# A change to a kernel

A Trainium2 kernel in raw Bass. Each change is traced through the code before it is run; then its result is given, and at the end why.

## The inputs

From the reference program:

~~~python
kernel_name = 'mk_early_fusion_d4_tok_img256_r4_555438'
~~~

The reference program's inputs, by name, type and shape:

~~~text
x: float32 [4, 1, 128, 512]
txt: float32 [4, 512, 64]
L0_tok_W: float32 [64, 64]
L0_tok_b: float32 [64]
L0_tok_pos_embed: float32 [1, 1024, 64]
L0_attn_Wq: float32 [64, 64]
L0_attn_bq: float32 [64]
L0_attn_Wk: float32 [64, 64]
L0_attn_bk: float32 [64]
L0_attn_Wv: float32 [64, 64]
L0_attn_bv: float32 [64]
L0_ffn_Wr: float32 [64, 8]
L0_ffn_br: float32 [8]
L0_ffn_W1: float32 [8, 64, 128]
L0_ffn_b1: float32 [8, 128]
L0_ffn_W2: float32 [8, 128, 64]
L0_ffn_b2: float32 [8, 64]
L0_ffn_gamma: float32 [64]
L0_ffn_beta: float32 [64]
L1_attn_w_qkv: float32 [192, 64]
L1_attn_b_qkv: float32 [192]
L1_attn_w_proj: float32 [64, 64]
L1_attn_b_proj: float32 [64]
L1_ffn_route_id: int32 [64]
L1_ffn_Wi: float32 [128, 64]
L1_ffn_bi: float32 [128]
L1_ffn_Wr: float32 [2, 16, 128, 128]
L1_ffn_br: float32 [2, 16, 128]
L1_ffn_Ws: float32 [2, 1, 128, 128]
L1_ffn_bs: float32 [2, 1, 128]
L1_ffn_Wo: float32 [64, 128]
L1_ffn_bo: float32 [64]
L2_attn_W: float32 [64, 64]
L2_attn_b: float32 [64]
L2_ffn_router_w: float32 [32, 64]
L2_ffn_router_b: float32 [32]
L2_ffn_W1: float32 [32, 64, 16]
L2_ffn_b1: float32 [32, 16]
L2_ffn_W2: float32 [32, 16, 64]
L2_ffn_b2: float32 [32, 64]
L3_attn_ln_gamma: float32 [64]
L3_attn_ln_beta: float32 [64]
L3_attn_Wq: float32 [64, 64]
L3_attn_bq: float32 [64]
L3_attn_Wk: float32 [64, 64]
L3_attn_bk: float32 [64]
L3_attn_Wv: float32 [64, 64]
L3_attn_bv: float32 [64]
L3_attn_Wpos: float32 [64, 64]
L3_attn_u_bias: float32 [4, 16]
L3_attn_v_bias: float32 [4, 16]
L3_attn_Wout: float32 [64, 64]
L3_attn_bout: float32 [64]
L3_ffn_ln1_w: float32 [64]
L3_ffn_ln2_w: float32 [64]
L3_ffn_wq: float32 [64, 64]
L3_ffn_wk: float32 [32, 64]
L3_ffn_wv: float32 [32, 64]
L3_ffn_wo: float32 [64, 64]
L3_ffn_router_w: float32 [8, 64]
L3_ffn_w1: float32 [8, 170, 64]
L3_ffn_w2: float32 [8, 64, 170]
L3_ffn_w3: float32 [8, 170, 64]
~~~

## The kernel

This version passes the check below. Parts that the changes do not touch are left out, as marked.

~~~python
import concourse.bass as bass
from concourse import mybir
from contextlib import ExitStack
import numpy as np
F32 = mybir.dt.float32
I32 = mybir.dt.int32
F32R = mybir.dt.float32r
BF16 = mybir.dt.bfloat16
ALU = mybir.AluOpType
ACT = mybir.ActivationFunctionType
AX = mybir.AxisListType
B, D, P = 4, 64, 128
NP_, NT = 1024, 512
S = NP_ + NT
T = S // P
TP = NP_ // P
NB = S // 512
# ... lines 18 to 23 left out
HEADS, DH = 4, 16
# ... lines 25 to 36 left out
SIGNALS = {
    "embed": {"weights_spread": 2, "rstd_ready": 2, "xt_copied": 3, "emb_psum": 1, "xt_psum": 3, "stack_psum": 6, "high_ready": 6, "low_ready": 6,
        "v_psum": 2, "vec_step": 13, "var_ready": 2, "normed": 1},
    "attn0": {"strips_ready": 12, "strips_copied": 12, "probs_ready": 24, "rows_summed": 12, "pt_by_act": 24, "scores_ready": 12, "pt_psum": 36, "ctx_ready": 12,
        "max_ready": 12, "pt_by_vec": 12, "vec_step": 12, "ctx_copied": 12},
    "mean0": {"rstd_ready": 2, "mean_psum": 1, "logit_psum": 1, "vec_step": 12, "var_ready": 2, "normed": 1,
        "mean_ready": 1},
    "route0": {"exp_out": 3, "vec_step": 33, "exp_in": 3},
    "moe0": {"rstd_ready": 4, "xt_copied": 3, "hid_ready": 6, "xt_psum": 3, "hid_psum": 6, "out_psum": 2,
        "vec_step": 43, "var_ready": 4, "normed": 1, "weights_ready": 1},
    "qkv1": {"weights_spread": 4, "rstd_ready": 2, "xt_copied": 3, "high_ready": 12, "xt_psum": 3, "stack_psum": 12,
        "v_psum": 2, "vec_step": 12, "var_ready": 2, "normed": 1, "low_ready": 12},
    "attn1": {"strips_ready": 24, "strips_copied": 24, "probs_ready": 48, "rows_summed": 24, "pt_by_act": 48, "scores_ready": 24, "pt_psum": 72, "ctx_ready": 24,
        "max_ready": 24, "pt_by_vec": 24, "vec_step": 24, "ctx_copied": 24},
    "moe1": {"rstd_ready": 2, "xt_copied": 6, "hid_ready": 3, "expert_ready": 8, "xt_psum": 6, "proj_psum": 2,
        "hid_psum": 3, "expert_psum": 8, "out_psum": 2, "bias_ready": 1, "vec_step": 15, "var_ready": 2, "normed": 1},
    "sim2": {"pool_step": 1, "rstd_ready": 3, "xt_copied": 6, "xt_psum": 6, "v_psum": 2, "vec_step": 17,
        "var_ready": 3, "normed": 2, "square_psum": 1},
    "attn2": {"moments_psum": 2, "deviation": 1, "var_ready": 1, "row_copied": 12, "counted": 60, "thresholds_ready": 16, "probs_ready": 12,
        "scores_ready": 12, "unsure_summed": 12, "pt_psum": 12, "pt_by_act": 12, "pt_by_vec": 7, "strips_ready": 12, "strips_copied": 12,
        "ctx_ready": 12, "vec_step": 222, "unsure_ready": 12, "sparse_ready": 12, "ctx_copied": 12},
    "moe2": {"rstd_ready": 2, "xt_copied": 6, "hid_ready": 12, "xt_psum": 6, "logit_psum": 1, "hid_psum": 12,
        "out_psum": 2, "vec_step": 18, "var_ready": 2, "normed": 2},
    "rel3a": {"pool_step": 8, "upper_cleared": 1, "rstd_ready": 4, "rot_used": 6, "xt_copied": 3, "qv_ready": 6,
        "content_ready": 6, "xt_psum": 3, "v_psum": 2, "q_psum": 6, "k_psum": 6, "rot_psum": 6, "vec_step": 27,
        "bias_ready": 1, "var_ready": 4, "normed": 1, "v_copied": 1, "k_copied": 6, "rot_ready": 6},
    "attn3a": {"strips_ready": 24, "strips_copied": 24, "queries_alone": 24, "probs_ready": 48, "rows_summed": 24, "pt_by_act": 48, "scores_ready": 24, "side_ready": 24,
        "pt_psum": 72, "ctx_ready": 24, "vec_step": 48, "side_read": 24, "max_ready": 24, "pt_by_vec": 24,
        "ctx_copied": 24},
    "rel3b": {"pool_step": 6, "rot_used": 6, "qv_ready": 6, "content_ready": 6, "q_psum": 6, "k_psum": 6,
        "rot_psum": 6, "k_copied": 6, "rot_ready": 6},
    "attn3b": {"strips_ready": 24, "strips_copied": 24, "queries_alone": 24, "probs_ready": 48, "rows_summed": 24, "pt_by_act": 48, "scores_ready": 24, "side_ready": 24,
        "pt_psum": 72, "ctx_ready": 24, "vec_step": 48, "side_read": 24, "max_ready": 24, "pt_by_vec": 24,
        "ctx_copied": 24},
# ... lines 71 to 79 stand in the diff
}
def const_layout():
    return [
        ("ident", P, P), ("mask_low", P, P), ("mask_line", P, P + 1),
        ("mean", P, P), ("half", P, 2 * T), ("iota8", P, 8), ("iota32", P, 32),
        ("tok_w", 65, D), ("pos", P, TP * D),
        ("q0", 65, D), ("k0", 65, D), ("v0", 65, D),
        ("wr0", 65, E0), ("w1_0", 65, E0 * F0), ("w2_0", P, E0 * D), ("b2_0", P, E0 * D), ("gamma0", P, D), ("beta0", P, D),
        ("q1", 65, D), ("k1", 65, D), ("v1", 65, D), ("proj1", 65, D),
        ("wi1", 65, HID1), ("ws1", P, 2 * HID1), ("bs1", P, 2), ("wo1", P, D), ("bo1", P, D),
        ("w2a", 65, D), ("rw2", 65, E2), ("w1_2", P, C2 * P), ("w2_2", P, C2 * D), ("b2_2", P, D),
        ("gamma3", P, D), ("beta3", P, D), ("wq3", 64, HEADS * 80), ("bq3", 80, HEADS), ("uv3", 80, HEADS),
        ("v3", 65, D), ("wk3", 65, HEADS * DH), ("wpos3", DH, HEADS * 2 * D), ("wout3", 65, D),
        ("rot_c", 64, S), ("rot_s", 64, S),
        ("rms1", P, D), ("rms2", P, D), ("wo4", 64, D),
        ("rt4", 64, E3), ("w2_4", HC3, E3 * 2 * D), ("w1_4", P, E3 * 2 * HC3), ("w3_4", P, E3 * 2 * HC3),
# ... lines 96 to 98 left out
CONST_AT = {}
# ... lines 100 to 106 left out
class Ledger:
# ... lines 108 to 115 left out
    def before(self, phase, name):
        phases = self.phases(phase)
        return sum(SIGNALS[p].get(name, 0) for p in phases[:phases.index(phase)])
# ... lines 119 to 132 left out
class Phase:
    def __init__(self, ledger, name):
        self.led, self.name, self.mine = ledger, name, {}
    def mark(self, name):
        self.mine[name] = self.mine.get(name, 0) + 1
        seen = self.led.seen.setdefault(self.name, {})
        seen[name] = seen.get(name, 0) + 1
        return self.led.sems[name], 1
    def after(self, name, k):
        return self.led.sems[name], self.led.before(self.name, name) + k
    def own(self, name):
        return self.after(name, self.mine[name])
# ... lines 145 to 147 left out
PLAN = [
    ["embed", "attn0", "mean0"],
    ["route0"],
    ["moe0", "qkv1", "attn1", "moe1", "sim2", "attn2", "moe2", "rel3a", "attn3a", "rel3b", "attn3b",
     "rope4", "attn4", "moe4"],
# ... lines 153 to 156 left out
def build(nc, consts, patches, txt, route, w_route, pe_low, pe_up, out):
    with ExitStack() as ctx:
# ... lines 159 to 168 left out
        ctxt = sb("ctxt", [P, T, D])
# ... lines 170 to 183 left out
        big = sb("big", [P, 4 * S])
        setup_in = big
        rope_t = sb("rope_t", [P, 2, T, DH])
        w_qkv4 = sb("w_qkv4", [P, P])
        row_max = sb("row_max", [P, NB, 16])
        ident_b = sb("ident_b", [P, P], BF16)
        future_b = sb("future_b", [P, P], BF16)
# ... lines 191 to 196 left out
        rinv = sb("rinv", [P, 48])
# ... lines 198 to 211 left out
        bias3 = sb("bias3", [80, HEADS])
# ... lines 213 to 215 left out
        ps = ctx.enter_context(nc.psum_tensor("ps", [P, 8, 512], F32))
        xp = qup[0:65, 0, 0:NP_]
        txt_in = qup[:, 1, 0:(T - TP) * D].rearrange("p (t d) -> p t d", d=D)
        prob = big[:, 0:2 * S].rearrange("p (s n) -> p s n", s=2)
        pt = big[:, 2 * S:4 * S].rearrange("p (s g n) -> p s g n", s=2, g=NB)
        hid = big[:, :].rearrange("p (c n) -> p c n", c=4)
        xt2 = qup[:, 0, :]
        xa = big[:, 0:S].rearrange("p (t n) -> p t n", n=P)
        work = qup[:, 0, :]
        twice = big[:, 0:2 * P].rearrange("p (w r d) -> p w r d", w=2, r=2)
        spread = big[:, 0:4 * P].rearrange("p (w h r d) -> p w h r d", w=2, h=2, r=4)
        sparse = work
        qt = qlo[:, 0, :]
        row_copy = (held[:, 0, :], held[:, 1, :], big[:, S:2 * S], big[:, 3 * S:4 * S], qlo[:, 1, :], qup[:, 1, :])
        qv = big[:, 0:2 * 512].rearrange("p (s n) -> p s n", s=2)
        rt1 = big[0:D, 1024:2048].rearrange("p (s n) -> p s n", s=2)
        rt2 = big[0:D, 2048:3072].rearrange("p (s n) -> p s n", s=2)
# ... lines 233 to 239 stand in the diff
        hh = big[0:HC3, 1024:1024 + 2048].rearrange("p (s c n) -> p s c n", s=2, c=2)
        moe_w = big[:, 4096:4096 + 512]
        xx = big[:, 4608:4608 + T * P].rearrange("p (t r d) -> p t r d", r=2, d=D)
        def K(name):
            rows, at, cols = CONST_AT[name]
            return cst[0:rows, at:at + cols]
        def W(name):
            _, at, cols = CONST_AT[name]
            return cst[:, at:at + cols]
        STACK_BANKS = (0, 1, 2, 3, 7)
        ident = K("ident")
        v4 = v[:, :, :].rearrange("p t (g d) -> p t g d", g=2)
        wsi = K("ws1").rearrange("p (l n) -> p l n", l=2)
        spare = ctxt[:, :, :].rearrange("p t d -> p (t d)")
        moments = spare[:, 0:D + 1]
        cur = spare[:, 80:80 + 2 * T].rearrange("p (k n) -> p k n", k=2)
# ... lines 256 to 279 left out
        def chain(ph, eng):
            def link(ins):
                ins.then_inc(*ph.mark("vec_step"))
                eng.wait_ge(*ph.own("vec_step"))
            return link
        def pool_chain(ph, pool):
            def link(ins):
                ins.then_inc(*ph.mark("pool_step"))
                pool.wait_ge(*ph.own("pool_step"))
            return link
        def bc(ap, shape):
            return ap.unsqueeze(2).to_broadcast(shape)
        def per_token(ap):
            return ap.unsqueeze(1).to_broadcast([P, T, D])
        def norm_vec(ph, dve, src, dst, n, centre=True, eps=LN_EPS):
            done = [0, 0]
            tiles_of = [slice(0, T // 2), slice(T // 2, T)]
            def in_turn(step):
                for k, t in enumerate(tiles_of):
                    if done[k]:
                        dve.wait_ge(*ph.after("vec_step", done[k]))
                    step(t).then_inc(*ph.mark("vec_step"))
                    done[k] = ph.mine["vec_step"]
# ... lines 303 to 312 left out
            for k, t in enumerate(tiles_of):
                dve.wait_ge(*ph.after("vec_step", done[k]))
                nc.vector.tensor_scalar(st[:, 3, t], st[:, 2, t], 1.0 / D, eps, ALU.mult, ALU.add)\
                    .then_inc(*ph.mark("var_ready"))
            for k, t in enumerate(tiles_of):
                dve.wait_ge(*ph.after("rstd_ready", 2 * n - 1 + k))
                nc.vector.tensor_tensor(dst[:, t, :], xc[:, t, :], each(st[:, 4, :], t), ALU.mult)\
                    .then_inc(*ph.mark("vec_step"))
            dve.wait_ge(*ph.own("vec_step"))
        def norm_pool(ph, pool, n):
            for k, t in enumerate((slice(0, T // 2), slice(T // 2, T))):
                pool.wait_ge(*ph.after("var_ready", 2 * n - 1 + k))
                nc.gpsimd.tensor_tensor(st[:, 4, t], st[:, 3, t], K("half")[:, t], ALU.pow).then_inc(*ph.mark("rstd_ready"))
                pool.wait_ge(*ph.own("rstd_ready"))
        def clear_upper(ph, pool):
            nc.gpsimd.memset(qlo[D:P, :, :], 0.0).then_inc(*ph.mark("pool_step"))
            pool.wait_ge(*ph.own("pool_step"))
        def ready_vec(ph, dve, name="normed"):
            nc.vector.tensor_copy(st[:, 15, 0:1], st[:, 4, 0:1]).then_inc(*ph.mark(name))
        def keep_clock(bank, n):
            for _ in range(n):
                nc.tensor.matmul(ps[:, bank, :], ident, K("pos"), start=True, stop=True)
        def transpose_pe(ph, src, banks, width=D):
            for t in range(T):
                ins = nc.tensor.transpose(ps[0:width, banks[t // 4], (t % 4) * P:(t % 4 + 1) * P], src[:, t, :], ident)
                if t % 4 == 3:
                    ins.then_inc(*ph.mark("xt_psum"))
        def transpose_act(ph, act, dst, banks, n0=0, width=D):
            for j in range(NB):
                act.wait_ge(*ph.after("xt_psum", n0 + j + 1))
                nc.scalar.copy(dst[0:width, 512 * j:512 * (j + 1)], ps[0:width, banks[j], :]).then_inc(*ph.mark("xt_copied"))
        def rows_pe(ph, w, src, banks, name, n=D):
# ... lines 345 to 353 left out
        def qkv_pe(ph, pe):
            keep_clock(1, 9)
# ... lines 356 to 358 left out
            for i, (w, j) in enumerate(qkv_blocks()):
# ... lines 360 to 363 left out
        def qkv_act(ph, act):
            transpose_act(ph, act, xt, [0, 1, 2])
            for i, (w, j) in enumerate(qkv_blocks()):
# ... lines 367 to 369 left out
        def qkv_vec(ph, dve):
            for i, (w, j) in enumerate(qkv_blocks()):
# ... lines 372 to 385 left out
        def stack_pool(ph, pool):
            for w, name in enumerate(("q1", "k1")):
                for hd in range(2):
                    nc.gpsimd.tensor_copy(spread[:, w, hd, :, :],
                                          W(name)[:, 32 * hd:32 * hd + 32].unsqueeze(1).to_broadcast([P, 4, 32]))\
                        .then_inc(*ph.mark("weights_spread"))
                    pool.wait_ge(*ph.own("weights_spread"))
        def stack_pe(ph, pe):
# ... lines 394 to 396 left out
            for i, (hd, j, w) in enumerate(stack_blocks()):
# ... lines 398 to 405 left out
        def stack_act(ph, act):
            transpose_act(ph, act, xt, [0, 1, 2])
            for i, (hd, j, w) in enumerate(stack_blocks()):
                act.wait_ge(*ph.after("stack_psum", i + 1))
                nc.scalar.activation((q_stack, k_stack)[w][:, hd, 512 * j:512 * (j + 1)].bitcast(F32R), ps[:, 3 + i % 5, :],
                                     ACT.Identity, scale=(float(32 ** -0.5), 1.0)[w]).then_inc(*ph.mark("high_ready"))
        def stack_vec(ph, dve):
            for i, (hd, j, w) in enumerate(stack_blocks()):
                dve.wait_ge(*ph.after("high_ready", i + 1))
                for a, b in (((64, 128),), ((32, 64), (96, 128)))[w]:
                    part = (q_stack, k_stack)[w][a:b, hd, 512 * j:512 * (j + 1)]
                    ins = nc.vector.scalar_tensor_tensor(part.bitcast(F32R), ps[a:b, 3 + i % 5, :],
                                                         (float(32 ** -0.5), 1.0)[w], part, ALU.mult, ALU.subtract)
# ... lines 419 to 426 left out
        def before_groups(kind, u):
            return sum(groups(kind, q) for _, q in units_of(kind)[:u])
# ... lines 429 to 432 left out
        def copied(kind, u, g):
            name = copier(kind, g)
            last = sum(copier(kind, i) == name for i in range(g + 1))
            return name, last + sum(copier(kind, i) == name for _, q in units_of(kind)[:u] for i in range(groups(kind, q)))
        def context_of(kind, hd):
            w = {"attn0": D, "attn1": 32, "attn2": D}.get(kind, DH)
# ... lines 439 to 443 left out
        def attn_pool(ph, pool, kind):
            for u, (hd, q) in enumerate(units_of(kind)):
                if kind.startswith("attn3"):
# ... lines 447 to 450 left out
                    pool.wait_ge(*ph.own("queries_alone"))
# ... lines 452 to 454 left out
        def sum_rows(ph, pool, u):
# ... lines 456 to 458 left out
            pool.wait_ge(*ph.own("rows_summed"))
        def attn_pe(ph, pe, kind):
            units = units_of(kind)
            def scores(u, j):
# ... lines 463 to 467 left out
                bank = ps[:, 3 * (u % 2) + j, :]
                lo, hi = 4 * j, min(4 * j + 4, tiles(kind, q))
                qs = slice(q * P, (q + 1) * P)
                if kind.startswith("attn3"):
                    s = hd % 2
                    cut = min(max(q, lo), hi)
                    parts = [(lo, cut, qlo, klo), (cut, hi, qup, kup)]
                    parts = [(a, b, qq, kk) for a, b, qq, kk in parts if a < b]
                    for a, b, qq, kk in parts:
                        ins = nc.tensor.matmul(bank[:, (a - lo) * P:(b - lo) * P], qq[:, s, qs], kk[:, s, a * P:b * P],
                                               start=True, stop=True)
                elif kind == "attn1":
                    ins = nc.tensor.matmul(bank, q_stack[:, hd, qs].bitcast(F32R), k_stack[:, hd, lo * P:hi * P].bitcast(F32R),
                                           start=True, stop=True)
                else:
                    for part in range(2):
                        ins = nc.tensor.matmul(bank, q_stack[:, 0, qs].bitcast(F32R), k_stack[:, part, lo * P:hi * P].bitcast(F32R),
                                               start=(part == 0), stop=(part == 1))
                if hi == tiles(kind, q):
# ... lines 487 to 506 left out
            def context(u):
# ... lines 508 to 514 left out
                at = {"attn0": 0, "attn1": 32 * hd}.get(kind, 32 * (hd // 2))
# ... lines 516 to 533 left out
            for u in range(len(units)):
                ahead = u + 2 < len(units)
# ... lines 536 to 549 left out
        def copy_group(ph, eng, kind, u, g, copy):
# ... lines 551 to 555 left out
            copy(pt[:, slot_of(kind, u), g, 0:n], turned_bank(kind, u, g)[:, 0:n]).then_inc(*ph.mark(copier(kind, g)))
        def attn_act(ph, act, kind):
# ... lines 558 to 570 left out
            for u in range(len(units)):
                for g in range(groups(kind, units[u][1])):
                    if copier(kind, g) == "pt_by_act":
                        copy_group(ph, act, kind, u, g, nc.scalar.copy)
                if u + 1 < len(units):
                    exps(u + 1)
        def attn_vec(ph, dve, kind, dest):
            units = units_of(kind)
            link = chain(ph, dve)
            def place_side(u):
# ... lines 581 to 589 left out
                dve.wait_ge(*ph.own("side_read"))
# ... lines 591 to 606 left out
            def give(u):
                hd, q = units[u]
                dve.wait_ge(*ph.after("rows_summed", u + 1))
                link(nc.vector.reciprocal(rinv[:, u:u + 1], rowsum[:, u:u + 1]))
                dve.wait_ge(*ph.after("ctx_ready", u + 1))
                dest(u, hd, q, context_of(kind, hd), rinv[:, u:u + 1]).then_inc(*ph.mark("ctx_copied"))
            for u in range(len(units)):
                copy_group(ph, dve, kind, u, 1, nc.vector.tensor_copy)
                if u > 0:
                    take(u - 1)
                    give(u - 1)
# ... lines 618 to 622 left out
            give(len(units) - 1)
# ... lines 624 to 627 left out
        def vec_copies(u):
            return sum(by_vec(i) for i in range(u))
        def counts_in(s):
            return [(s - k + 1, k) for k in (4, 3, 2, 1, 5) if 0 <= s - k + 1 < T]
        def counted_by(s):
            return sum(len(counts_in(i)) for i in range(s + 1))
# ... lines 634 to 637 left out
        def sparse_pe(ph, pe):
# ... lines 639 to 651 left out
            def turn(u):
# ... lines 653 to 656 left out
                for i in range(T):
                    ins = nc.tensor.transpose(ps[:, 3 + i // 4, (i % 4) * P:(i % 4 + 1) * P], prob[:, 0, i * P:(i + 1) * P], ident)
                ins.then_inc(*ph.mark("pt_psum"))
            def context(u):
# ... lines 661 to 664 left out
                for i in range(T):
                    ins = nc.tensor.matmul(ps[D * (i % 2):D * (i % 2) + D, 6, 0:P], v[:, i, :],
                                           pt[:, 0, i // 4, (i % 4) * P:(i % 4 + 1) * P],
                                           start=(i < 2), stop=(i >= T - 2), skip_group_check=True)
# ... lines 669 to 686 left out
        def sparse_act(ph, act):
            def copy_row(u):
# ... lines 689 to 691 left out
                nc.scalar.copy(row_copy[u % ROWS_HELD], ps[:, 0:NB, :].rearrange("p b n -> p (b n)")).then_inc(*ph.mark("row_copied"))
            def count(s, i):
                unit, k = counts_in(s)[i]
# ... lines 695 to 700 left out
                nc.scalar.activation(counted_out[n % 3], row_copy[unit % ROWS_HELD], ACT.Sign, scale=-1.0, bias=cur[:, 0, unit:unit + 1],
                                     accum_out=signs[:, unit:unit + 1]).then_inc(*ph.mark("counted"))
            def weigh(u):
                act.wait_ge(*ph.after("sparse_ready", u + 1))
                if u >= 1:
                    act.wait_ge(*ph.after("pt_psum", u))
                nc.scalar.activation(prob[:, 0, :], sparse, ACT.Exp, accum_out=rowsum[:, u:u + 1]).then_inc(*ph.mark("probs_ready"))
            def turned(u):
# ... lines 709 to 712 left out
                nc.scalar.copy(pt[:, 0, 0:g, :].rearrange("p g n -> p (g n)"), ps[:, 3:3 + g, :].rearrange("p b n -> p (b n)"))\
                    .then_inc(*ph.mark("pt_by_act"))
            copy_row(0)
            for s in slots():
# ... lines 717 to 723 left out
                if 0 <= s - PASSES < T:
                    weigh(s - PASSES)
                if s + 1 < T:
                    copy_row(s + 1)
        def sparse_vec(ph, dve, dest):
            link = chain(ph, dve)
            def start():
# ... lines 731 to 747 left out
                dve.wait_ge(*ph.own("thresholds_ready"))
            def move(s):
                a, b = moving(s)
                n = b - a
                at = slice(a, b)
                pair = [P, 2, n]
                dve.wait_ge(*ph.after("counted", counted_by(s) - (1 if s >= PASSES - 1 else 0)))
                link(nc.vector.tensor_scalar(cur[:, 1, at], signs[:, at], -1.0, float(S - 121), ALU.mult, ALU.add))
                nc.vector.tensor_tensor(masks[:, 0, at], cur[:, 1, at], cur[:, 1, at], ALU.mult)
                nc.vector.tensor_scalar(masks[:, 1, at], cur[:, 1, at], 0.0, None, ALU.is_ge)
                nc.vector.tensor_scalar(masks[:, 2, at], cur[:, 1, at], 0.0, None, ALU.is_lt)
                link(nc.vector.tensor_scalar(ends[:, :, 1, at], ends[:, :, 1, at], KEEP, None, ALU.mult))
                for w in range(2):
                    ins = nc.vector.copy_predicated(ends[:, w, :, at], masks[:, 1 + w, at].unsqueeze(1).to_broadcast(pair).bitcast(I32),
                                                    cur[:, :, at])
                link(ins)
                nc.vector.tensor_scalar(masks[:, 0, at], masks[:, 0, at], 7.5 ** 2, None, ALU.is_gt)
                nc.vector.tensor_tensor(steps[:, 0, at], ends[:, 0, 1, at], ends[:, 1, 1, at], ALU.subtract)
                link(nc.vector.tensor_tensor(steps[:, 2, at], ends[:, 1, 0, at], ends[:, 0, 0, at], ALU.subtract))
                link(nc.vector.reciprocal(steps[:, 1, at], steps[:, 0, at]))
                link(nc.vector.tensor_tensor(steps[:, 1, at], steps[:, 1, at], ends[:, 0, 1, at], ALU.mult))
                link(nc.vector.tensor_tensor(steps[:, 1, at], steps[:, 1, at], steps[:, 2, at], ALU.mult))
                link(nc.vector.tensor_tensor(steps[:, 1, at], steps[:, 1, at], ends[:, 0, 0, at], ALU.add))
                nc.vector.copy_predicated(cur[:, 0, at], masks[:, 0, at].bitcast(I32), steps[:, 1, at]).then_inc(*ph.mark("thresholds_ready"))
                dve.wait_ge(*ph.own("thresholds_ready"))
# ... lines 773 to 777 left out
            def finish(u, step):
# ... lines 779 to 782 left out
                else:
                    give(u)
            def select(u, s):
# ... lines 786 to 817 left out
                dve.wait_ge(*ph.own("sparse_ready"))
# ... lines 819 to 821 left out
            def give(u):
                dve.wait_ge(*ph.after("probs_ready", u + 1))
                link(nc.vector.reciprocal(rinv[:, u:u + 1], rowsum[:, u:u + 1]))
                dve.wait_ge(*ph.after("ctx_ready", u + 1))
                dest(u, 0, u, context_of("attn2", 0), rinv[:, u:u + 1]).then_inc(*ph.mark("ctx_copied"))
            start()
            for s in slots():
                last = s - PASSES + 1
                a, b = moving(s)
                if a < b:
                    move(s)
                if 0 <= last < T:
                    select(last, s)
                elif last >= T:
                    finish(last - 2, 0)
                    finish(last - 2, 1)
        def q4(e):
# ... lines 839 to 859 stand in the diff
                last = hi == q + 1
                ins = nc.tensor.matmul(bank, q4(hd)[:, q * P:(q + 1) * P].bitcast(F32R),
                                       k4(hd // 2)[:, lo * P:hi * P].bitcast(F32R), start=True, stop=not last,
                                       skip_group_check=True)
                if last:
# ... lines 865 to 995 stand in the diff
            def put(u, hd, q, o, r):
                return nc.vector.tensor_scalar(ctxt[:, q, w * hd:w * hd + w], o, r, None, ALU.mult)
            return put
        def top2_onehots(link, src, oh1, oh2, tmp, m, iota, shape):
            for oh, s in ((oh1, src), (oh2, tmp)):
                link(nc.vector.tensor_reduce(m, s, AX.X, ALU.max))
                link(nc.vector.tensor_tensor(oh, s, bc(m, shape), ALU.is_equal))
                link(nc.vector.tensor_tensor(oh, oh, iota, ALU.mult))
                link(nc.vector.tensor_reduce(m, oh, AX.X, ALU.max))
                link(nc.vector.tensor_tensor(oh, oh, bc(m, shape), ALU.is_equal))
                if oh is oh1 and oh2 is not None:
                    link(nc.vector.scalar_tensor_tensor(tmp, oh, -BIG, src, ALU.mult, ALU.add))
                if oh2 is None:
                    return
        block = ctx.enter_context(nc.Block())
# ... lines 1011 to 1059 left out
        def _(pool):
# ... lines 1061 to 1074 left out
            with pool.Fori(0, B) as b:
# ... lines 1076 to 1102 left out
                for half, name in enumerate(("rel3a", "rel3b")):
                    ph = Phase(led, name)
                    link = pool_chain(ph, pool)
                    if half == 0:
# ... lines 1107 to 1109 left out
                        pool.wait_ge(*ph.own("upper_cleared"))
                        norm_pool(ph, pool, 1)
                        norm_pool(ph, pool, 2)
                    for i in range(2 * NB):
# ... lines 1114 to 1120 left out
                        pool.wait_ge(*ph.own("rot_used"))
# ... lines 1122 to 1128 left out
                for rows, what in ((q_stack[64:P, :, :], 0.0), (q_more[64:P, :, :], 0.0), (k_stack[64:P, :, :], 1.0),
                                   (v4[:, :, :, DH:DH + 1], 1.0)):
                    nc.gpsimd.memset(rows, what).then_inc(*ph.mark("rows_cleared"))
                    pool.wait_ge(*ph.own("rows_cleared"))
                for j in range(NB):
                    ts = slice(4 * j, 4 * j + 4)
                    pool.wait_ge(*ph.after("low_ready", j + 1))
                    nc.gpsimd.tensor_copy(halves[:, ts, 0:HEADS, 2:4, :].rearrange("p t e w d -> p t e (w d)"),
                                          halves[:, ts, 0:HEADS, 0:2, :].rearrange("p t e w d -> p t e (w d)"))
                    nc.gpsimd.tensor_copy(halves[:, ts, HEADS:6, 2, :], halves[:, ts, HEADS:6, 1, :])
                    nc.gpsimd.tensor_copy(halves[:, ts, HEADS:6, 3, :], halves[:, ts, HEADS:6, 0, :])\
                        .then_inc(*ph.mark("spread_ready"))
                ph.leave(pool)
                Phase(led, "attn4").leave(pool)
# ... lines 1143 to 1147 left out
        def _(act):
# ... lines 1149 to 1158 left out
            for n in (1, 2):
                act.wait_ge(*ph.after("exp_in", n))
                nc.scalar.activation(r0[:, 1, :, :], r0[:, 0, :, :], ACT.Exp).then_inc(*ph.mark("exp_out"))
            act.wait_ge(*ph.after("exp_in", 3))
            nc.scalar.activation(r0s[:, 3, :], r0s[:, 2, :], ACT.Exp).then_inc(*ph.mark("exp_out"))
            ph.leave(act)
            led.end_pass(act, B + 1)
            with act.Fori(0, B) as b:
# ... lines 1167 to 1214 left out
                for half, name in enumerate(("rel3a", "rel3b")):
# ... lines 1216 to 1219 left out
                    for i in range(2 * NB):
                        s, j = i // NB, i % NB
                        hd = 2 * half + s
                        bank, cols = 4 * (i % 2), slice(512 * j, 512 * (j + 1))
# ... lines 1224 to 1226 left out
                        nc.scalar.activation(qv[0:DH, i % 2, :], ps[0:DH, bank, :], ACT.Identity,
                                             bias=bias3[0:DH, hd:hd + 1], scale=0.125).then_inc(*ph.mark("qv_ready"))
                        if half == 0 and i == 0:
                            act.wait_ge(*ph.after("upper_cleared", 1))
                        for content in (qlo, qup):
                            ins = nc.scalar.activation(content[64:80, s, cols], ps[64:80, bank, :], ACT.Identity,
                                                       bias=bias3[64:80, hd:hd + 1], scale=0.125)
# ... lines 1234 to 1241 left out
                for j in range(NB):
                    act.wait_ge(*ph.after("turned_ready", j + 1))
                    nc.scalar.copy(halves[:, 4 * j:4 * j + 4, :, 0, :].bitcast(F32R), turned[:, 4 * j:4 * j + 4, :, :])\
                        .then_inc(*ph.mark("high_ready"))
                for i in range(0, 6 * NB, 2):
                    j, e = i // 6, i % 6
                    act.wait_ge(*ph.after("stack_psum", i + 1))
                    dst = q4(e) if e < HEADS else k4(e - HEADS)
                    nc.scalar.activation(dst[0:64, 512 * j:512 * (j + 1)].bitcast(F32R), ps[0:64, STACK_BANKS[i % 5], :],
                                         ACT.Identity, scale=0.25 if e < HEADS else 1.0).then_inc(*ph.mark("stack_by_act"))
                ph.leave(act)
                ph = Phase(led, "attn4")
# ... lines 1254 to 1258 left out
                for j in range(NB):
                    nc.scalar.copy(x_high[:, 512 * j:512 * (j + 1)].bitcast(F32R), ps[:, j, :]).then_inc(*ph.mark("high_ready"))
                act.wait_ge(*ph.after("exp_in", 1))
                nc.scalar.activation(lg[:, 1, :], lg[:, 0, :], ACT.Exp).then_inc(*ph.mark("exp_out"))
# ... lines 1263 to 1270 left out
        def _(pe):
# ... lines 1272 to 1300 left out
            with pe.Fori(0, B) as b:
# ... lines 1302 to 1343 left out
                for layer in range(2):
# ... lines 1345 to 1348 left out
                    for j in range(NG // GPB):
                        bank = ps[:, 4 * layer + j, :]
                        w = GRP * GPB
                        nc.tensor.matmul(bank[:, 0:w], wsi[:, layer, :], hid[:, layer, w * j:w * (j + 1)], start=True, stop=False,
                                         skip_group_check=True)
                        for i in range(GPB):
                            g = GPB * j + i
                            ins = nc.tensor.matmul(bank[:, GRP * i:GRP * (i + 1)], rw[:, layer, g, 0:HID1],
                                                   hid[:, layer, GRP * g:GRP * (g + 1)], start=False, stop=(i == GPB - 1),
                                                   skip_group_check=True)
# ... lines 1359 to 1406 left out
                for half, name in enumerate(("rel3a", "rel3b")):
# ... lines 1408 to 1415 left out
                    def content(i):
                        s, j = i // NB, i % NB
                        hd = 2 * half + s
                        bank, cols = 4 * (i % 2), slice(512 * j, 512 * (j + 1))
# ... lines 1420 to 1424 left out
                        at = CONST_AT["wk3"][1] + DH * hd
# ... lines 1426 to 1428 left out
                    for i in range(2 * NB):
                        hd, bank = 2 * half + i // NB, 4 * (i % 2)
# ... lines 1431 to 1494 left out
                for n in range(NB * E3):
                    j, e = n // E3, n % E3
                    for c in range(2):
# ... lines 1498 to 1502 left out
                        for k, name in enumerate(("gate_psum", "up_psum")):
                            at = (k * E3 * 2 + 2 * e + c) * HC3
# ... lines 1505 to 1515 left out
        def _(dve):
# ... lines 1517 to 1526 left out
            at = 2 * S
# ... lines 1528 to 1608 left out
            with dve.Fori(0, B) as b:
# ... lines 1610 to 1627 left out
                dve.wait_ge(*ph.own("weights_ready"))
# ... lines 1629 to 1698 left out
                for half, name in enumerate(("rel3a", "rel3b")):
# ... lines 1700 to 1713 left out
                    for i in range(2 * NB):
                        s, j = i // NB, i % NB
                        bank, cols = 4 * (i % 2), slice(512 * j, 512 * (j + 1))
# ... lines 1717 to 1762 left out
                for i in range(1, 6 * NB, 2):
# ... lines 1764 to 1766 left out
                    nc.vector.tensor_scalar(dst[0:64, 512 * j:512 * (j + 1)].bitcast(F32R), ps[0:64, STACK_BANKS[i % 5], :],
                                            0.25 if e < HEADS else 1.0, None, ALU.mult).then_inc(*ph.mark("stack_by_vec"))
# ... lines 1769 to 1778 left out
                dve.wait_ge(*ph.own("proj_read"))
# ... lines 1780 to 1870 left out
    for hd in range(HEADS):
# ... lines 1872 to 1874 left out
def _layout(a):
# ... lines 1876 to 1909 left out
    for hd in range(HEADS):
# ... lines 1911 to 1937 left out
    for name, (rows, at, cols) in CONST_AT.items():
        assert c[name].shape == (rows, cols), (name, c[name].shape)
        part = c[name]
# ... lines 1941 to 1959 left out
~~~

## The check

Each version is built for the chip and then run in the instruction-level simulator with its race detector on. The run must end, and the outputs must be finite and agree with the reference within bounds. A version can fail by a data race, a semaphore race, a deadlock, NaN or inf, wrong values, a read of memory that it has not written, or a refusal by the build. The simulator fills memory that was never written with NaN and refuses most reads of bytes that still belong to an earlier tile.

## Change 1, to the kernel above

~~~diff
--- before.py
+++ after.py
@@ -71,9 +71,9 @@
     "rope4": {"rstd_ready": 4, "xt_copied": 6, "xt_psum": 6, "proj_psum": 2, "qkv_psum": 3, "turned_ready": 3,
         "high_ready": 3, "low_ready": 3, "spread_ready": 3, "stack_psum": 18, "stack_by_act": 9, "stack_by_vec": 9, "rows_cleared": 4,
         "vec_step": 24, "var_ready": 4, "normed": 1},
-    "attn4": {"part_ready": 96, "part_read": 96, "shift_ready": 3, "shift_psum": 3, "shift_by_act": 6, "shift_by_vec": 6,
-        "cross_psum": 48, "cross_done": 48, "sums_ready": 3, "sums_copied": 3, "turn_psum": 3, "ctx_written": 3,
-        "vec_step": 9},
+    "attn4": {"part_ready": 96, "part_read": 96, "shift_ready": 6, "shift_psum": 6, "shift_by_act": 24,
+        "cross_psum": 42, "cross_done": 42, "sums_ready": 6, "sums_copied": 6, "turn_psum": 6, "ctx_written": 6,
+        "vec_step": 18},
     "moe4": {"rstd_ready": 2, "xt_copied": 6, "high_ready": 3, "exp_out": 1, "silu_ready": 48, "xt_psum": 6,
         "proj_psum": 2, "logit_psum": 1, "gate_psum": 48, "up_psum": 48, "down_psum": 24, "proj_read": 1,
         "vec_step": 54, "var_ready": 2, "normed": 1, "low_ready": 3, "exp_in": 1, "gated": 48, "mixed": 12},
@@ -233,7 +233,7 @@
         turned = big[:, 0:T * 96].rearrange("p (t e d) -> p t e d", e=6, d=DH)
         crossed = big[:, T * 96:(T + 4) * 96].rearrange("p (t e d) -> p t e d", e=6, d=DH)
         halves = big[:, (T + 4) * 96:(5 * T + 4) * 96].rearrange("p (t e w d) -> p t e w d", e=6, w=4, d=DH)
-        weight = big[:, 0:8 * 512].rearrange("p (s n) -> p s n", s=8)
+        weight = big[:, 0:8 * 512].rearrange("p (s e n) -> p s e n", s=4, e=HEADS)
         sums = big[:, 8 * 512:9 * 512]
         shift = sq[:, 0:8, :].rearrange("p (t u) d -> p t (u d)", u=2)
         sg = big[0:HC3, 0:1024].rearrange("p (s n) -> p s n", s=2)
@@ -839,21 +839,23 @@
             return (q_stack, q_more)[e // 2][:, e % 2, :]
         def k4(g):
             return k_stack[:, g, :]
-        def parts4(jb):
-            return [(hd, 4 * jb + i, lo, min(lo + 4, 4 * jb + i + 1))
-                    for i in range(4) for hd in range(HEADS) for lo in range(0, 4 * jb + i + 1, 4)]
-        def parts_before(jb):
-            return sum(len(parts4(i)) for i in range(jb))
-        def steps4(jb):
-            return 4 * (jb + 1)
-        def cross_before(jb):
-            return sum(2 * steps4(i) for i in range(jb))
-        def reach(jb, kt):
-            return max(0, kt - 4 * jb) * P
+        seq4 = (1, 2, 3, 4, 5, 0)
+        half4 = 2 * P
+        def parts4(p):
+            return [(hd, 2 * seq4[p] + i, lo, min(lo + 4, 2 * seq4[p] + i + 1))
+                    for i in range(2) for hd in range(HEADS) for lo in range(0, 2 * seq4[p] + i + 1, 4)]
+        def parts_before(p):
+            return sum(len(parts4(i)) for i in range(p))
+        def steps4(p):
+            return 2 * (seq4[p] + 1)
+        def cross_before(p):
+            return sum(steps4(i) for i in range(p))
+        def reach(p, kt):
+            return max(0, kt - 2 * seq4[p]) * P
         def causal_pe(ph, pe):
-            def part(jb, i):
-                hd, q, lo, hi = parts4(jb)[i]
-                n = parts_before(jb) + i
+            def part(p, i):
+                hd, q, lo, hi = parts4(p)[i]
+                n = parts_before(p) + i
                 if n >= 2:
                     pe.wait_ge(*ph.after("part_read", n - 1))
                 bank = ps[:, 5 + n % 2, 0:(hi - lo) * P]
@@ -865,131 +867,145 @@
                     ins = nc.tensor.matmul(bank[:, (q - lo) * P:(q - lo + 1) * P], ident_b[:, :], future_b[:, :],
                                            start=False, stop=True, skip_group_check=True)
                 ins.then_inc(*ph.mark("part_ready"))
-            def shifts(jb):
-                pe.wait_ge(*ph.after("shift_ready", jb + 1))
-                if jb >= 2:
-                    pe.wait_ge(*ph.after("ctx_written", jb - 1))
-                for i in range(4):
-                    ins = nc.tensor.matmul(ps[:, 4, i * P:(i + 1) * P], shift[:, i, :], ident, start=True, stop=True)
+            def shifts(p):
+                pe.wait_ge(*ph.after("shift_ready", p + 1))
+                if p >= 1:
+                    pe.wait_ge(*ph.after("shift_by_act", HEADS * p))
+                for i in range(2):
+                    ins = nc.tensor.matmul(ps[:, 4, i * P:(i + 1) * P], shift[:, i, :], ident, start=True, stop=True,
+                                           skip_group_check=True)
                 ins.then_inc(*ph.mark("shift_psum"))
-            def cross(jb, kt, g):
-                m = cross_before(jb) + 2 * kt + g
-                off = reach(jb, kt)
-                if kt == 0 and g == 0:
-                    pe.wait_ge(*ph.after("shift_by_act", 2 * (jb + 1)))
-                    pe.wait_ge(*ph.after("shift_by_vec", 2 * (jb + 1)))
+            def cross(p, kt):
+                m = cross_before(p) + kt
+                off = reach(p, kt)
+                if kt == 0:
+                    pe.wait_ge(*ph.after("shift_by_act", HEADS * (p + 1)))
                 if m >= 2:
                     pe.wait_ge(*ph.after("cross_done", m - 1))
-                edge = kt >= 4 * jb
+                edge = kt >= 2 * seq4[p]
+                for hd in range(HEADS):
+                    at = half4 * (hd % 2) + off
+                    bank = ps[:, 2 * (m % 2) + hd // 2, :]
+                    ins = nc.tensor.matmul(bank[:, at:at + half4 - off], k4(hd // 2)[:, kt * P:(kt + 1) * P].bitcast(F32R),
+                                           q4(hd)[:, half4 * seq4[p] + off:half4 * (seq4[p] + 1)].bitcast(F32R),
+                                           start=True, stop=not edge, skip_group_check=True)
+                    if edge:
+                        ins = nc.tensor.matmul(bank[:, at:at + P], future_b[:, :], ident_b[:, :], start=False, stop=True,
+                                               skip_group_check=True)
+                ins.then_inc(*ph.mark("cross_psum"))
+            def weigh(p, kt):
+                m = cross_before(p) + kt
+                off = reach(p, kt)
+                at = half4 * (p % 2)
+                if kt == 0 and p >= 2:
+                    pe.wait_ge(*ph.after("sums_copied", p - 1))
+                pe.wait_ge(*ph.after("cross_done", m + 1))
+                for hd in range(HEADS):
+                    ins = nc.tensor.matmul(ps[32 * hd:32 * hd + 32, 7, at + off:at + half4], v4[:, kt, hd // 2, :],
+                                           weight[:, m % 4, hd, off:half4], start=(kt == 0), stop=(kt == steps4(p) - 1),
+                                           skip_group_check=True)
+                if kt == steps4(p) - 1:
+                    ins.then_inc(*ph.mark("sums_ready"))
+            def turn_back(p):
+                pe.wait_ge(*ph.after("sums_copied", p + 1))
+                if p >= 1:
+                    pe.wait_ge(*ph.after("ctx_written", p))
                 for i in range(2):
-                    bank = ps[:, 2 * (m % 2) + i, :]
-                    ins = nc.tensor.matmul(bank[:, off:512], k4(g)[:, kt * P:(kt + 1) * P].bitcast(F32R),
-                                           q4(2 * g + i)[:, 512 * jb + off:512 * (jb + 1)].bitcast(F32R),
-                                           start=True, stop=not edge, skip_group_check=True)
-                for i in range(2 if edge else 0):
-                    bank = ps[:, 2 * (m % 2) + i, :]
-                    ins = nc.tensor.matmul(bank[:, off:off + P], future_b[:, :], ident_b[:, :], start=False, stop=True,
-                                           skip_group_check=True)
-                ins.then_inc(*ph.mark("cross_psum"))
-            def weigh(jb, kt):
-                m = cross_before(jb) + 2 * kt
-                off = reach(jb, kt)
-                if kt == 0 and jb >= 1:
-                    pe.wait_ge(*ph.after("sums_copied", jb))
-                pe.wait_ge(*ph.after("cross_done", m + 2))
-                for hd in range(HEADS):
-                    ins = nc.tensor.matmul(ps[32 * hd:32 * hd + 32, 7, off:512], v4[:, kt, hd // 2, :],
-                                           weight[:, 2 * (m % 4) + hd, off:512], start=(kt == 0), stop=(kt == steps4(jb) - 1))
-                if kt == steps4(jb) - 1:
-                    ins.then_inc(*ph.mark("sums_ready"))
-            def turn_back(jb):
-                pe.wait_ge(*ph.after("sums_copied", jb + 1))
-                if jb >= 1:
-                    pe.wait_ge(*ph.after("ctx_written", jb))
-                if jb + 1 < NB:
-                    pe.wait_ge(*ph.after("shift_by_act", 2 * (jb + 2)))
-                    pe.wait_ge(*ph.after("shift_by_vec", 2 * (jb + 2)))
-                for i in range(4):
-                    ins = nc.tensor.transpose(ps[:, 4, i * P:(i + 1) * P], sums[:, i * P:(i + 1) * P], ident)
+                    ins = nc.tensor.transpose(ps[:, 4, half4 + i * P:half4 + (i + 1) * P],
+                                              sums[:, half4 * (p % 2) + i * P:half4 * (p % 2) + (i + 1) * P], ident)
                 ins.then_inc(*ph.mark("turn_psum"))
+            def first_parts(p):
+                if p < len(seq4):
+                    part(p, 0)
+                    part(p, 1)
             for i in range(len(parts4(0))):
                 part(0, i)
-            keep_clock(7, 4)
+            keep_clock(7, 2)
+            first_parts(1)
             shifts(0)
-            for jb in range(NB):
-                ahead = len(parts4(jb + 1)) if jb + 1 < NB else 0
-                def parts_until(third):
-                    for i in range(ahead * (third - 1) // (3 * steps4(jb)), ahead * third // (3 * steps4(jb))):
-                        part(jb + 1, i)
-                for kt in range(steps4(jb)):
-                    cross(jb, kt, 0)
-                    parts_until(3 * kt + 1)
-                    cross(jb, kt, 1)
-                    if kt == 0 and jb > 0:
-                        turn_back(jb - 1)
-                    parts_until(3 * kt + 2)
+            for p in range(len(seq4)):
+                rest = len(parts4(p + 1)) - 2 if p + 1 < len(seq4) else 0
+                for kt in range(steps4(p)):
+                    cross(p, kt)
+                    begin, end = 2 + rest * kt // steps4(p), 2 + rest * (kt + 1) // steps4(p)
+                    middle = (begin + end) // 2
+                    for i in range(begin, middle):
+                        part(p + 1, i)
+                    if kt == steps4(p) - 1 and p + 1 < len(seq4):
+                        for i in range(middle, end):
+                            part(p + 1, i)
+                        first_parts(p + 2)
+                        shifts(p + 1)
                     if kt > 0:
-                        weigh(jb, kt - 1)
-                    parts_until(3 * kt + 3)
-                weigh(jb, steps4(jb) - 1)
-                if jb + 1 < NB:
-                    shifts(jb + 1)
-            turn_back(NB - 1)
+                        weigh(p, kt - 1)
+                    elif p > 0:
+                        weigh(p - 1, steps4(p - 1) - 1)
+                    if kt == 1 and p > 0:
+                        turn_back(p - 1)
+                    if kt < steps4(p) - 1:
+                        for i in range(middle, end):
+                            part(p + 1, i)
+            weigh(len(seq4) - 1, steps4(len(seq4) - 1) - 1)
+            turn_back(len(seq4) - 1)
         def causal_act(ph, act):
-            def shift_rows(jb):
-                act.wait_ge(*ph.after("shift_psum", jb + 1))
-                for hd in (0, 1):
-                    nc.scalar.copy(q4(hd)[64:66, 512 * jb:512 * (jb + 1)].bitcast(F32R), ps[32 * hd:32 * hd + 2, 4, :])\
-                        .then_inc(*ph.mark("shift_by_act"))
+            def shift_rows(p):
+                act.wait_ge(*ph.after("shift_psum", p + 1))
+                for hd in range(HEADS):
+                    nc.scalar.copy(q4(hd)[64:66, half4 * seq4[p]:half4 * (seq4[p] + 1)].bitcast(F32R),
+                                   ps[32 * hd:32 * hd + 2, 4, 0:half4]).then_inc(*ph.mark("shift_by_act"))
+            def copy_sums(p):
+                act.wait_ge(*ph.after("sums_ready", p + 1))
+                if p >= 2:
+                    act.wait_ge(*ph.after("turn_psum", p - 1))
+                at = half4 * (p % 2)
+                nc.scalar.copy(sums[:, at:at + half4], ps[:, 7, at:at + half4]).then_inc(*ph.mark("sums_copied"))
             shift_rows(0)
-            for jb in range(NB):
-                for kt in range(steps4(jb)):
-                    off = reach(jb, kt)
-                    for g in range(2):
-                        m = cross_before(jb) + 2 * kt + g
-                        act.wait_ge(*ph.after("cross_psum", m + 1))
-                        nc.scalar.activation(weight[:, 2 * (m % 4):2 * (m % 4) + 2, off:512],
-                                             ps[:, 2 * (m % 2):2 * (m % 2) + 2, off:512], ACT.Exp)\
-                            .then_inc(*ph.mark("cross_done"))
-                if jb + 1 < NB:
-                    shift_rows(jb + 1)
-                act.wait_ge(*ph.after("sums_ready", jb + 1))
-                if jb >= 1:
-                    act.wait_ge(*ph.after("turn_psum", jb))
-                nc.scalar.copy(sums, ps[:, 7, :]).then_inc(*ph.mark("sums_copied"))
+            for p in range(len(seq4)):
+                for kt in range(steps4(p)):
+                    if kt == steps4(p) - 1 and p + 1 < len(seq4):
+                        shift_rows(p + 1)
+                    m = cross_before(p) + kt
+                    off = reach(p, kt)
+                    act.wait_ge(*ph.after("cross_psum", m + 1))
+                    nc.scalar.activation(weight[:, m % 4, :, off:half4],
+                                         ps[:, 2 * (m % 2):2 * (m % 2) + 2, :].rearrange("p b (e n) -> p (b e) n", e=2)[:, :, off:half4],
+                                         ACT.Exp).then_inc(*ph.mark("cross_done"))
+                    if kt == 0 and p > 0:
+                        copy_sums(p - 1)
+            copy_sums(len(seq4) - 1)
         def causal_vec(ph, dve):
             link = chain(ph, dve)
-            def give(jb):
-                dve.wait_ge(*ph.after("turn_psum", jb + 1))
-                out4 = ps[:, 4, :].rearrange("p (t e d) -> p t e d", t=4, e=HEADS)
-                scale = rinv[:, 0:16].rearrange("p (t e) -> p t e", e=HEADS)
+            def give(p):
+                dve.wait_ge(*ph.after("turn_psum", p + 1))
+                out4 = ps[:, 4, half4:2 * half4].rearrange("p (t e d) -> p t e d", t=2, e=HEADS)
+                scale = rinv[:, 0:8].rearrange("p (t e) -> p t e", e=HEADS)
                 link(nc.vector.reciprocal(scale, out4[:, :, :, DH]))
-                nc.vector.tensor_tensor(ctxt[:, 4 * jb:4 * jb + 4, :].rearrange("p t (e d) -> p t e d", e=HEADS),
-                                        out4[:, :, :, 0:DH], scale.unsqueeze(3).to_broadcast([P, 4, HEADS, DH]), ALU.mult)\
+                nc.vector.tensor_tensor(ctxt[:, 2 * seq4[p]:2 * seq4[p] + 2, :].rearrange("p t (e d) -> p t e d", e=HEADS),
+                                        out4[:, :, :, 0:DH], scale.unsqueeze(3).to_broadcast([P, 2, HEADS, DH]), ALU.mult)\
                     .then_inc(*ph.mark("ctx_written"))
-            for jb in range(NB):
-                for i, (hd, q, lo, hi) in enumerate(parts4(jb)):
-                    n = parts_before(jb) + i
+            for p in range(len(seq4)):
+                if p >= 1:
+                    dve.wait_ge(*ph.own("shift_ready"))
+                for i, (hd, q, lo, hi) in enumerate(parts4(p)):
+                    if i == 7 and p >= 2:
+                        give(p - 2)
+                    n = parts_before(p) + i
                     dve.wait_ge(*ph.after("part_ready", n + 1))
-                    unit = 4 * (q % 4) + hd
+                    unit = 4 * (q % 2) + hd
                     nc.vector.tensor_reduce(row_max[:, lo // 4, unit:unit + 1], ps[:, 5 + n % 2, 0:(hi - lo) * P], AX.X, ALU.max)\
                         .then_inc(*ph.mark("part_read"))
                 dve.wait_ge(*ph.own("part_read"))
-                for i in range(1, jb + 1):
-                    link(nc.vector.tensor_tensor(row_max[:, 0, :], row_max[:, 0, :], row_max[:, i, :], ALU.max))
-                if jb >= 1:
-                    dve.wait_ge(*ph.after("shift_psum", jb))
-                pair = shift[:, :, :].rearrange("p t (e c) -> p (t e) c", e=HEADS)
-                link(nc.vector.tensor_scalar(pair[:, :, 0].bitcast(F32R), row_max[:, 0, :], -1.0, None, ALU.mult))
-                nc.vector.scalar_tensor_tensor(pair[:, :, 1].bitcast(F32R), row_max[:, 0, :], -1.0, pair[:, :, 0],
+                top = row_max[:, 0, 0:8]
+                for i in range(1, (2 * seq4[p] + 5) // 4):
+                    link(nc.vector.tensor_tensor(top, top, row_max[:, i, 0:8], ALU.max))
+                if p >= 1:
+                    dve.wait_ge(*ph.after("shift_psum", p))
+                pair = shift[:, 0:2, :].rearrange("p t (e c) -> p (t e) c", e=HEADS)
+                link(nc.vector.tensor_scalar(pair[:, :, 0].bitcast(F32R), top, -1.0, None, ALU.mult))
+                nc.vector.scalar_tensor_tensor(pair[:, :, 1].bitcast(F32R), top, -1.0, pair[:, :, 0],
                                                ALU.mult, ALU.subtract).then_inc(*ph.mark("shift_ready"))
-                dve.wait_ge(*ph.after("shift_psum", jb + 1))
-                for hd in (2, 3):
-                    nc.vector.tensor_copy(q4(hd)[64:66, 512 * jb:512 * (jb + 1)].bitcast(F32R), ps[32 * hd:32 * hd + 2, 4, :])\
-                        .then_inc(*ph.mark("shift_by_vec"))
-                if jb >= 1:
-                    give(jb - 1)
-            give(NB - 1)
+            give(len(seq4) - 2)
+            give(len(seq4) - 1)
         def add_to_h(u, hd, q, o, r):
             return nc.vector.scalar_tensor_tensor(h[:, q, :], o, r, h[:, q, :], ALU.mult, ALU.add)
         def to_ctxt(w):
~~~

### Trace

1. Hunks in order.
- `SIGNALS["attn4"]`: new counts, `shift_by_vec` dropped.
- `weight`: the same 4096 columns of `big`, now [4 slots, 4 heads, 256].
- Helpers: six blocks of two query tiles in order `seq4`, `half4 = 256`.
- `causal_pe`: `shifts` writes bank 4 columns 0:256, `turn_back` bank 4 columns 256:512, `weigh` alternates halves of bank 7, `cross` uses banks 0 to 3; new issue order.
- `causal_act`: all four shift copies, `copy_sums` by halves.
- `causal_vec`: `give` reads bank 4 columns 256:512 and moves to part 7; `row_max` columns 0:8.

2. Counts. `seq4` = 1,2,3,4,5,0 gives steps 4,6,8,10,12,2, total 42, equal to `cross_psum` and `cross_done`. `cross_before` = 0,4,10,18,28,40. Parts per block: 8,16,16,24,24,8, total 96; `parts_before` = 0,8,24,40,64,88. `shift_by_act` = 6×4 = 24. `vec_step`: max links `(2*seq4+5)//4 - 1` = 0,1,1,2,2,0 = 6, plus 6 pair links and 6 reciprocals = 18. `give` runs for p−2 = 0..3 at i == 7 (every block has at least 8 parts), then 4 and 5: six. All match.

3. Are all parts issued once and in order? Block 0 is issued up front, then `first_parts(1)`. In loop p, indices 2 to len−1 of block p+1 are covered, and `first_parts(p+2)` follows at the last kt. For p=4, rest = 6 over 12 steps covers 2..7, and `first_parts(6)` is empty. The n values rise in order, as the vector loop reads them.

4. Is `row_max` filled? Block seq 1: q=2,3, lo=0 only, no link. Seq 2: q=4,5, lo 0 and 4, one link over row 1. Seq 5: q=10,11, rows 0..2. Both tiles of a block have the same chunk count, so units 0..7 are written in each row read. The reduces of block p+1 sit behind `dve.wait_ge(*ph.own("shift_ready"))`, which covers the last read of `top`.

5. Deadlock at the start? Part n=9 waits `part_read` 8, met by block 0. `shifts(0)` waits `shift_ready` 1, which the vector engine gives without needing parts 8 or 9. At the last kt of block 0, `first_parts(2)` n=24 waits `part_read` 23, n=25 waits 24; both are block 1 reads. `shifts(1)` then gets `shift_ready` 2, whose `shift_psum` 1 is long met. ScalarE does `shift_rows(p+1)` before the last exp of p; `shifts(p+1)` precedes `weigh(p, kt-1)` and needs no such exp. No cycle here.

6. Deadlock at `give`? `give(0)` at i=7 of block 2 waits `turn_psum` 1, from `turn_back(0)` at p=1, kt=1. Block 2 has rest 14 over 6 steps: kt=0 issues parts 2,3; kt=1 has begin 4, end 6, middle 5, so only part 4 precedes `turn_back(0)`. Part 4 needs reads up to i=2. For p=2 (22 over 8) part 4 again; p=3 (22 over 10) part 4; p=4 none beyond 1. Each `turn_back` is issued before a part that needs read 7. `turn_back(4)` at p=5 waits `ctx_written` 4 from `give(3)` in block 5, met. No cycle.

7. Bank 7 accumulation. `weigh(p-1, last)` is issued at p, kt=0, and `weigh(p, 0)` at kt=1, so the groups do not interleave. The `start` clears bits only, per the Trainium skill, PSUM — Partial Sum Buffer, so the other half's data stays. At kt=0, off = 0 for every block, so all 256 columns are started.

8. Bank 7 against `copy_sums(p-1)`. `weigh(p,0)` waits only `sums_copied` p−1, which covers block p−2's half. ScalarE order: exp(p,0), `copy_sums(p-1)`, exp(p,1). For p=1: `weigh(1,0)` waits `cross_done` m+1 = 5, which is exp(1,0), issued before `copy_sums(0)`. `copy_sums(0)` waits `sums_ready` 1, from `weigh(0,3)`. TensorE after that issues parts, `cross(1,1)`, part 4, then `weigh(1,0)` into `ps[.., 7, 256:512]`; `turn_back(0)` with its `sums_copied` 1 wait comes after it. `cross(1,1)` has m=5 and waits `cross_done` 4 only. So nothing orders the ScalarE read of `ps[:, 7, 0:256]` with the TensorE write to bank 7 columns 256:512 on all four quadrants. The same page states that two engines on one bank and quadrant collide even at disjoint columns. The old code waited `sums_copied` jb before the first `weigh`; that wait is now one block looser.

9. Bank 4, `give` against `shifts` and `shift_rows`. `give(0)` runs on VectorE at i=7 of block 2, before `shift_ready` 3 in the vector queue. `shifts(2)` waits `shift_ready` 3, an increment on a later vector instruction, and `own("part_read")` lies between; no wait names `ctx_written`, since `shifts` lost it. The order rests on the vector queue being strict FIFO. At the tail, `give(4)` waits `turn_psum` 5, issued after `cross(5,0)` which waited `shift_by_act` 24, so the ScalarE reads are done. `turn_back(p-1)` likewise follows `cross(p,0)` with `shift_by_act` 4(p+1). `shifts(p+1)` after `turn_back(p-1)` is on the same engine. At p=5 nothing else uses bank 4. `shift_rows(p+1)` follows `shifts(p+1)`, hence after `give(p-1)`. Bank 4 holds up, and bytes are disjoint as well.

10. Banks 0 to 3. Two heads share a bank: head 0 starts columns off:256, adds the mask, then head 1 starts 256+off:512. The second start comes after head 0's group is complete, so no partial sum is lost. Overwrite of the bank pair waits `cross_done` m−1. The exp reads `off:half4` of each head, all written.

11. `weight` slot m%4. exp(m) overwrites what `weigh(m-4)` read. `weigh(m-4)` is issued in the trip of `cross(m-3)`, before `cross(m)`, whose `cross_psum` the exp waits on; matmuls complete in program order per the Trainium skill, TensorE: Matmul & The Clock Gate. Closed by `act.wait_ge(*ph.after("cross_psum", m + 1))`.

12. `sums` halves: `copy_sums(p)` waits `turn_psum` p−1, the transpose that read that half. `shift` rewrite waits `shift_psum` p. `rinv[:, 0:8]` rewrite in `give(p+1)` waits `turn_psum` p+2, which followed `ctx_written` p+1.

13. `q4` rows 64:66. Parts of block p+1 read `q4(hd)` columns of their own block; the shift copy into them follows `shifts(p+1)`, issued after those parts. `first_parts(p+2)` reads other columns. Blocks keep disjoint columns, so rows 64:66 are still zero when the maxima are taken. `keep_clock(7, 2)` precedes the first `weigh` on the same engine.

14. Weighing. Counts, loop order and byte-level dependencies close. The open item is step 8: at each of five block changes the ScalarE read of one half of bank 7 and the TensorE write of the other half have no ordering wait. `copy_sums(0)` is released by `weigh(0,3)`, and `weigh(1,0)` follows a few matmuls later with no dependency on it. The check counts a PSUM bank conflict as a data race, so the forecast is that this is reported first, at p=1 of the first batch; a detector working by bytes only would let the version pass.

Verdict before the run: it fails with a data race (chance of passing: 42 in 100).

### Result

The version failed with a data race.

~~~text
PsumBankConflict: PSUM bank conflict (core 0): PE WRITE(ps) and the earlier Activation READ(ps) both use PSUM bank 7, partitions 0-31, and nothing orders them: the earlier instruction is Activation instruction #775 and engine PE is only synchronized with Activation instructions through #774.
Prior Instruction I-2895 : ACT TensorCopy wait:S[sums_ready]>=1 out=[dt.float32@big_set+4096:[[6144, 128], [1, 256]]] in=[dt.float32@ps_set+3584:[[4096, 128], [1, 256]]]  update:S[sums_copied]++1
Current Instruction I-8061 :  PE Matmult wait:S[cross_done]>=5 out=[dt.float32@ps_set+3840:[[4096, 32], [1, 256]]] in=[dt.float32@big_set:[[6144, 128], [1, 256]], dt.float32@v_set:[[768, 128], [1, 32]]] start_tensor_calc=True stop_tensor_calc=False tile_size=(128, 32) tile_position=(0, 0) 
~~~

## Trying a fix

Step 8 found it. ACT #775, waiting `sums_ready` 1, is `copy_sums(0)` reading bank 7 columns 0:256; PE I-8061, waiting `cross_done` 5, is `weigh(1, 0)` writing columns 256:512. PE knows ACT through #774, `exp(1, 0)`. The first `weigh` must wait `sums_copied` p.

~~~diff
--- before.py
+++ after.py
@@ -898,6 +898,6 @@
                 off = reach(p, kt)
                 at = half4 * (p % 2)
-                if kt == 0 and p >= 2:
-                    pe.wait_ge(*ph.after("sums_copied", p - 1))
+                if kt == 0 and p >= 1:
+                    pe.wait_ge(*ph.after("sums_copied", p))
                 pe.wait_ge(*ph.after("cross_done", m + 1))
                 for hd in range(HEADS):
~~~

`weigh(p, 0)` now follows `copy_sums(p - 1)`, the only ScalarE read of bank 7 near it, at all five block changes. No cycle arises: that copy needs `exp(p, 0)`, `weigh(p - 1, last)` and `turn_back(p - 3)`, all fed by work issued earlier, and `turn_back(p - 1)` already waits the same count next. No signal total moves. The risk left is a second conflict, most likely around bank 4, whose order rests on the vector queue and on waits of other instructions. Chance of passing: 88 in 100.

The patched version passed the check.

The run confirms the wait: no bank conflict or deadlock was reported, though the patched version was not run on a chip. The patch cures the fault, since each later block's first `weigh` is now ordered after the previous copy. It gives up the overlap of `copy_sums(p - 1)` with `weigh(p, 0)`, while the alternating halves and the rest of the change stay. The forecast's worry about bank 4 brought no report.

## Why change 1 failed

The deciding rule stands in the Trainium skill, PSUM — Partial Sum Buffer: two engines must be kept apart by bank and quadrant, not by address. Before the change, `weigh` of each later block waited `sums_copied` jb, the previous block's copy.

A chip would be harmed whenever the two accesses overlap: the page reports `PSUM_COLLISION` and wrong read data, even at disjoint columns; not run on a chip.

The trace in hindsight. The forecast was right. Step 8 decided it.

Step 14's doubt about a detector working "by bytes only" is settled: the checker works by bank and quadrant.

Step 9 ordered `give` before `shifts` on bank 4 through VectorE queue order and the `part_read` wait. The patched version keeps those lines and drew no report, which settles nothing about the chip.

Step 13's "rows 64:66 are still zero" rests on the `rows_cleared` memsets; the wait on them in VectorE's code is left out. The trace named no second fault, and the run showed none.

To carry over. When a change splits a PSUM bank by columns and drops or loosens a wait, check that any two engines' accesses to the same bank and quadrant are still ordered, even where their columns are disjoint.
